# A change to a kernel

A Trainium2 kernel in raw Bass. Each change is traced through the code before it is run; then its result is given, and at the end why.

## The inputs

The reference program's inputs, by name, type and shape:

~~~text
L0_attn_a_x: float32 [16, 256, 128]
L0_attn_a_Wq: float32 [128, 128]
L0_attn_a_bq: float32 [128]
L0_attn_a_Wk: float32 [128, 128]
L0_attn_a_bk: float32 [128]
L0_attn_a_Wv: float32 [128, 128]
L0_attn_a_bv: float32 [128]
L0_attn_a_W1: float32 [128, 128]
L0_attn_a_b1: float32 [128]
L0_attn_a_W2: float32 [512, 128]
L0_attn_a_b2: float32 [512]
L0_attn_a_W3: float32 [128, 512]
L0_attn_a_b3: float32 [128]
L0_attn_b_Wq: float32 [128, 128]
L0_attn_b_bq: float32 [128]
L0_attn_b_Wk: float32 [2, 128, 128]
L0_attn_b_bk: float32 [2, 128]
L0_attn_b_Wv: float32 [2, 128, 128]
L0_attn_b_bv: float32 [2, 128]
L0_attn_b_Wo: float32 [128, 128]
L0_attn_b_bo: float32 [128]
L0_attn_b_ln_g: float32 [128]
L0_attn_b_ln_b: float32 [128]
L0_ffn_router_w: float32 [8, 128]
L0_ffn_w1: float32 [8, 512, 128]
L0_ffn_w2: float32 [8, 128, 512]
L1_attn_a_in_proj_w: float32 [512, 128]
L1_attn_a_conv_w: float32 [256, 1, 4]
L1_attn_a_x_proj_w: float32 [96, 256]
L1_attn_a_dt_proj_w: float32 [256, 64]
L1_attn_a_dt_proj_b: float32 [256]
L1_attn_a_A_log: float32 [256, 16]
L1_attn_a_D: float32 [256]
L1_attn_a_out_proj_w: float32 [128, 256]
L1_attn_b_W_qkv: float32 [128, 384]
L1_attn_b_W_proj: float32 [128, 128]
L1_attn_b_b_proj: float32 [128]
L1_attn_b_lambda_q1: float32 [4]
L1_attn_b_lambda_k1: float32 [4]
L1_attn_b_lambda_q2: float32 [4]
L1_attn_b_lambda_k2: float32 [4]
L1_attn_b_subln_w: float32 [8]
L1_ffn_Wg: float32 [128, 8]
L1_ffn_W1: float32 [8, 128, 256]
L1_ffn_W2: float32 [8, 256, 128]
L2_attn_a_W_in: float32 [512, 128]
L2_attn_a_W_x: float32 [34, 256]
L2_attn_a_W_dt: float32 [256, 1]
L2_attn_a_b_dt: float32 [256]
L2_attn_a_A_log: float32 [256, 16]
L2_attn_a_B_bias: float32 [16]
L2_attn_a_C_bias: float32 [16]
L2_attn_a_B_norm_w: float32 [16]
L2_attn_a_C_norm_w: float32 [16]
L2_attn_a_rope_freqs: float32 [8]
L2_attn_a_D: float32 [256]
L2_attn_a_W_out: float32 [128, 256]
L2_attn_b_W_Q: float32 [128, 1024]
L2_attn_b_W_K: float32 [128, 1024]
L2_attn_b_W_V: float32 [128, 1024]
L2_attn_b_gn_weight: float32 [128]
L2_attn_b_gn_bias: float32 [128]
L2_ffn_signatures_raw: float32 [64, 128]
L2_ffn_knot_values: float32 [8]
L2_ffn_temperature: float32 [1]
L2_ffn_compress_w1: float32 [128, 32]
L2_ffn_compress_b1: float32 [32]
L2_ffn_compress_w2: float32 [32, 2]
L2_ffn_compress_b2: float32 [2]
L2_ffn_spline_w1: float32 [64, 2, 16]
L2_ffn_spline_b1: float32 [64, 16]
L2_ffn_spline_w2: float32 [64, 16, 1]
L2_ffn_spline_b2: float32 [64, 1]
L2_ffn_directions: float32 [64, 128]
L2_ffn_norm_gamma: float32 [128]
L2_ffn_norm_beta: float32 [128]
L2_ffn_output_scale: float32 [1]
L3_attn_a_q_w: float32 [128, 128]
L3_attn_a_kv_w: float32 [16, 128]
L3_attn_a_proj_w: float32 [128, 128]
L3_attn_a_proj_b: float32 [128]
L3_attn_b_Wq: float32 [128, 128]
L3_attn_b_bq: float32 [128]
L3_attn_b_Wk: float32 [128, 128]
L3_attn_b_bk: float32 [128]
L3_attn_b_Wv: float32 [128, 128]
L3_attn_b_bv: float32 [128]
L3_attn_b_Wo: float32 [128, 128]
L3_attn_b_bo: float32 [128]
L3_attn_b_g1: float32 [128]
L3_attn_b_be1: float32 [128]
L3_attn_b_W1: float32 [128, 512]
L3_attn_b_b1: float32 [512]
L3_attn_b_W2: float32 [512, 128]
L3_attn_b_b2: float32 [128]
L3_attn_b_g2: float32 [128]
L3_attn_b_be2: float32 [128]
L3_ffn_router_w: float32 [8, 128]
L3_ffn_router_b: float32 [8]
L3_ffn_w1: float32 [8, 1024, 128]
L3_ffn_b1: float32 [8, 1024]
L3_ffn_w2: float32 [8, 128, 512]
L3_ffn_b2: float32 [8, 128]
~~~

## The kernel

This version passes the check below. Parts that the changes do not touch are left out, as marked.

~~~python
from contextlib import ExitStack
import numpy as np
import concourse.bass as bass
from concourse import mybir
F32 = mybir.dt.float32
BF16 = mybir.dt.bfloat16
U32 = mybir.dt.uint32
I32 = mybir.dt.int32
ALU = mybir.AluOpType
ACT = mybir.ActivationFunctionType
AX = mybir.AxisListType
P = 128
# ... lines 13 to 16 left out
GROUP = GT * P
GROUPS = TILES // GT
# ... lines 19 to 30 left out
    def sb(self, name, shape, dt=F32):
        return self.stack.enter_context(self.nc.sbuf_tensor(f"{self.name}_{name}", shape, dt))
# ... lines 33 to 60 left out
def load_all(nc, k, weights):
    NT, NC = 64, 8
    NS = NC + NT
    with Scope(nc, "load") as s:
# ... lines 65 to 84 left out
        def _(dve):
            nc.vector.memset(k.PICK[:], 0.0).then_inc(cleared, 1)
            nc.vector.memset(k.ones[:], 1.0)
# ... lines 88 to 255 left out
def keep_best_two(nc, dve, s, values, best, early, keep):
# ... lines 257 to 260 left out
    weight = early[:].rearrange("p (a e) -> p a e", a=1).to_broadcast([P, TILES, 8])
    def per_tile(buf):
        return buf[:].rearrange("p (t a) -> p t a", a=1).to_broadcast([P, TILES, 8])
# ... lines 264 to 280 left out
def softmax8(nc, k, name, top2_first, bias=None):
    with Scope(nc, name) as s:
# ... lines 283 to 290 left out
        def per_tile(ap):
            return ap.rearrange("p (t a) -> p t a", a=1).to_broadcast([P, TILES, 8])
        @block.vector
        def _(dve):
            if bias is not None:
                nc.vector.tensor_tensor(logits, logits, bias[:].rearrange("p (a e) -> p a e", a=1)
                                        .to_broadcast([P, TILES, 8]), ALU.add)
# ... lines 298 to 322 left out
def sparse_experts(nc, k, name, consts, choices, up_chunks, chunks, gated=False):
# ... lines 324 to 328 left out
    before, carry, carry8, steps, tile_no = (consts[f"c_{n}"] for n in ("before", "carry16", "carry8", "steps", "tile_no"))
    with Scope(nc, name) as s:
# ... lines 331 to 382 left out
        def _(dve):
# ... lines 384 to 390 left out
            counts = incl[:].rearrange("p h e t -> p (h e) t")[:, :, HT - 1:HT].to_broadcast([P, 16, HT])
            nc.vector.tensor_tensor(reach[:], counts, steps[:].rearrange("p (a n) -> p a n", a=1).to_broadcast([P, 16, HT]), ALU.is_gt)
# ... lines 393 to 404 left out
            nc.vector.tensor_tensor(by_expert, by_expert, base[:].rearrange("p (n a) -> p n a", a=1).to_broadcast([P, 16, HT]), ALU.add)
# ... lines 406 to 420 left out
            last_tile = ends[:].rearrange("p (h a e) -> p h a e", h=2, a=1)[:, :, :, 0:7].to_broadcast([P, 2, NH, 7])
            nc.vector.tensor_tensor(own[:], last_tile, tile_no[:, 0:NH].rearrange("p (h j e) -> p h j e", h=1, e=1).to_broadcast([P, 2, NH, 7]), ALU.is_le)
# ... lines 423 to 427 left out
            if choices == 2:
                for c, chosen in enumerate((low, high)):
                    nc.vector.tensor_tensor(hit[:], by_token, half_of(chosen[:]).rearrange("p h (t a) -> p h t a", a=1).to_broadcast([P, 2, HT, 8]), ALU.is_equal)
# ... lines 431 to 442 left out
            def shift(j):
# ... lines 444 to 446 left out
                for n, (to, came) in enumerate(((shifted_b, up_b), (shifted_a, up))):
                    bias = biases[:, bass.ds(first + (1 - n) * chunks, chunks)].rearrange("p (c a) -> p c a", a=1).to_broadcast([P, chunks, P])
# ... lines 449 to 517 left out
        def _(pool):
            if gated:
                nc.gpsimd.tensor_tensor(spread[:],
                                        k.bufs["L3_ffn_b2"][:].rearrange("p (a d) -> p a d", a=1).to_broadcast([P, HT, D]),
                                        k.bufs["c_own_tile"][:].rearrange("p (t a) -> p t a", a=1).to_broadcast([P, HT, D]),
# ... lines 523 to 560 left out
        def _(pe):
# ... lines 562 to 564 left out
            nc.tensor.matmul(ranks[1], k.ones[:], mask[:].rearrange("p h e t -> p (h e t)"), start=True, stop=True).then_inc(ranked, 1)
# ... lines 566 to 632 left out
def claim_by_capacity(nc, k, name):
    cap = TOKENS // 8
    BITS = 30
    with Scope(nc, name) as s:
        before, carry, weight = s.sb("before", [P, P]), s.sb("carry", [P, 8 * TILES]), s.sb("weight", [P, 8, TILES])
# ... lines 638 to 640 left out
        turned, same, lines = s.sb("turned", [P, 256]), s.sb("same", [P, P]), s.sb("lines", [8, P])
# ... lines 642 to 651 left out
        def over_tiles(ap):
            return ap.rearrange("p (e a) -> p e a", a=1).to_broadcast([P, 8, TILES])
        def over_experts(ap):
            return ap.rearrange("p (a t) -> p a t", a=1).to_broadcast([P, 8, TILES])
# ... lines 656 to 664 left out
        def _(dve):
# ... lines 666 to 673 left out
            for n in range(BITS // 2):
                nc.vector.tensor_tensor(cand[:], best[:].bitcast(U32).to_broadcast([P, 4]), bits[:, n, :], ALU.bitwise_or)
# ... lines 676 to 684 left out
            nc.vector.tensor_copy(lines[:], best[0:8, 0:1].to_broadcast([8, P])).then_inc(lined, 1)
# ... lines 686 to 732 left out
        def _(pe):
# ... lines 734 to 744 left out
            nc.tensor.matmul(total[:], k.ones[:], count[:], start=True, stop=True)
            nc.tensor.matmul(ties_before[:], before[:], ties, start=True, stop=True)
            nc.tensor.matmul(ties_tile[:], k.ones[:], ties, start=True, stop=True).then_inc(ranked, 1)
# ... lines 748 to 761 left out
def per_row(ap, n):
    return ap.rearrange("p (m a) -> p m a", a=1).to_broadcast([P, ap.shape[1], n])
def l0_attn_a(nc, k, name):
    PAIRS = BATCH // 2
    with Scope(nc, name) as s:
# ... lines 767 to 797 left out
        def _(pe):
# ... lines 799 to 815 left out
            def mix(u, m):
                since(pe, mixed, u - m)
                pe.wait_ge(exped, u + 1)
                for kt in range(TPB):
                    nc.tensor.matmul(den_ps[m], k.ones[:], e[m][:, kt, :], start=(kt == 0), stop=(kt == TPB - 1))
# ... lines 821 to 914 left out
        def _(dve):
            def add_bias(u, m):
                dve.wait_ge(projected, u + 1)
                nc.vector.tensor_tensor(qkv[m][:], proj[:, :, 0:3 * D],
                                        w["L0a_bqkv"][:].rearrange("p (a n) -> p a n", a=1).to_broadcast([P, TPB, 3 * D]), ALU.add).then_inc(biased, 1)
# ... lines 920 to 960 left out
def l0_attn_b(nc, k, name):
    QK = 3 * D
    HD = 8
    PAIRS = BATCH // 2
    with Scope(nc, name) as s:
# ... lines 966 to 976 left out
        on, ont = s.two("on", [P, TPB, D]), s.two("ont", [P, SEQ])
# ... lines 978 to 1096 left out
        def _(dve):
            def add_bias(u, m):
# ... lines 1099 to 1101 left out
                nc.vector.tensor_tensor(z[m][:, :, 4 * D:5 * D], proj_v[:, :, 0:D],
                                        w["L0b_b"][:, 4 * D:5 * D].rearrange("p (a d) -> p a d", a=1).to_broadcast([P, TPB, D]),
# ... lines 1104 to 1165 left out
def l3_attn_b(nc, k, name):
    HD, CH = 8, 4
    PAIRS = BATCH // 2
    with Scope(nc, name) as s:
# ... lines 1170 to 1181 left out
        rows, at, hid = s.two("rows", [P, TPB, D]), s.two("at", [P, SEQ]), s.two("hid", [P, CH, SEQ])
# ... lines 1183 to 1346 left out
        def _(dve):
            def over_tiles(ap):
                return ap.rearrange("p (a n) -> p a n", a=1).to_broadcast([P, TPB, ap.shape[1]])
# ... lines 1350 to 1417 left out
def l3_attn_a(nc, k, name):
    H, HD, WIN = 16, 8, 32
# ... lines 1420 to 1422 left out
    with Scope(nc, name) as s:
# ... lines 1424 to 1568 left out
        def _(dve):
# ... lines 1570 to 1590 left out
            def keep_v(u, m):
                dve.wait_ge(v_up, u + 1)
                blocks = w["c_blocks32x8"][:].rearrange("p (a n) -> p a n", a=1).to_broadcast([P, WPG, HB * HD])
# ... lines 1594 to 1613 left out
ED, CHH, NST = 256, 2, 16
class StateScan:
# ... lines 1616 to 1633 left out
    def pe_spread(self, pe, g, par, n):
        if n == 0:
            pe.wait_ge(self.split_ready, g + 1)
        self.nc.tensor.matmul(self.spread[:], self.pick[:, n:n + 1].to_broadcast([96, P]),
# ... lines 1638 to 1642 left out
    def sp_rows(self, sp, g, bc_ready):
# ... lines 1644 to 1649 left out
        for n in range(NST):
            if g > 0 or n >= 4:
                sp.wait_ge(self.hc_ready, g * (2 * NST) + 2 * (n - 3))
            sp.dma_start(self.c_rows[n % 4], self.c_kept[g % 2][n:n + 1, :].to_broadcast([P, GROUP])).then_inc(self.c_landed[n % 4], 16)
# ... lines 1654 to 1701 left out
    def dve_input(self, dve, g, par, n):
        dve.wait_ge(self.spread_ready, g * NST + (n + 1))
        b = self.spread[:].rearrange("p (a t) -> p a t", a=1).to_broadcast([P, CHH, GROUP])
# ... lines 1705 to 1721 left out
def l1_attn_a(nc, k, name):
    R, TAPS = 64, 4
    with Scope(nc, name) as s:
# ... lines 1725 to 1730 left out
        F = R + 2 * NST
# ... lines 1732 to 1738 left out
        aux = s.ps("aux", [P, 2, GROUP])
# ... lines 1740 to 1752 left out
        def _(pe):
            def project_in(q, j, ready):
                for i in range(CHH):
                    last = nc.tensor.matmul(aux[:, i, :], w["L1a_win"][:, (j + i) * P:(j + i + 1) * P],
# ... lines 1757 to 1764 left out
            def convolve(q, first, count):
                if first == 0:
                    pe.wait_ge(padded_ready, q + 1)
                for piece in range(first, first + count):
                    i, j = divmod(piece, TAPS)
                    last = nc.tensor.matmul(aux[:, i, :].rearrange("p (b t) -> p b t", b=BPG), taps[:, i, j, :], padded[:, i, :, j:j + SEQ],
# ... lines 1771 to 1773 left out
            def project_bc(q):
                pe.wait_ge(xc_ready, q + 1)
                for i in range(CHH):
                    last = nc.tensor.matmul(aux[0:F, 0, :], w["L1a_wx"][:, i * F:(i + 1) * F], flat_xc(q, i), start=(i == 0), stop=(i == 1))
                last.then_inc(bc_up, 1)
            def project_dt(q):
                pe.wait_ge(bc_ready, q + 1)
                since(pe, added, q - 1)
                for i in range(CHH):
                    last = nc.tensor.matmul(aux[:, i, :], w["L1a_wdt"][:, i * P:(i + 1) * P], dt[:], start=True, stop=True)
                last.then_inc(dt_up, 1)
            def project_out(q):
                pe.wait_ge(scan.y_ready, q + 1)
                for i in range(CHH):
                    for t in range(GT):
                        last = nc.tensor.matmul(aux[:, 1, t * P:(t + 1) * P], y[:, i, t * P:(t + 1) * P], w["L1a_wout"][:, i * D:(i + 1) * D],
# ... lines 1790 to 1864 left out
        def _(act):
            def pad(q):
                act.wait_ge(x_up, q + 1)
                since(act, conv_up, q)
                nc.scalar.copy(padded[:, :, :, TAPS - 1:], aux[:].rearrange("p i (b t) -> p i b t", b=BPG)).then_inc(padded_ready, 1)
            def keep_z(q):
                act.wait_ge(z_up, q + 1)
                since(act, scan.y_ready, q - 1)
                nc.scalar.copy(z[q % 2][:], aux[:]).then_inc(z_kept, 1)
            def gate_x(q):
# ... lines 1875 to 1877 left out
                nc.scalar.activation(xc[q % 2][:], aux[:].rearrange("p i (b t) -> p i b t", b=BPG), ACT.Silu).then_inc(xc_ready, 1)
# ... lines 1879 to 1881 left out
            def keep_bc(q):
                act.wait_ge(bc_up, q + 1)
                nc.scalar.copy(dt[:], aux[0:R, 0, :])
                since(act, scan.c_saved, 16 * q)
                nc.scalar.copy(scan.rest[0:2 * NST, :], aux[R:F, 0, :]).then_inc(bc_ready, 1)
            def sizes(q):
                act.wait_ge(dt_up, q + 1)
                since(act, delta_ready, q)
                for i in range(CHH):
                    nc.scalar.activation(soft[:, i, :], aux[:, i, :], ACT.Abs, bias=w["L1a_bdt"][:, i:i + 1])
            def positives(q):
                for i in range(CHH):
                    last = nc.scalar.activation(raw[:, i, :], aux[:, i, :], ACT.Relu, bias=w["L1a_bdt"][:, i:i + 1])
# ... lines 1895 to 1907 left out
            sizes(0)
# ... lines 1909 to 1913 left out
            for g in range(GROUPS):
                late = 2 if g == 0 else 0
                for n in range(NST):
                    if n == 0:
                        act.wait_ge(delta_ready, g + 1)
                    scan.act_state(act, g, g % 2, n, g == 0)
                    if n == (4 if g == 0 else 1):
                        if g + 1 < GROUPS:
                            gate_x(g + 1)
                        gate_z(g)
                    if g + 1 < GROUPS:
                        if n == (6 if g == 0 else 3):
                            keep_bc(g + 1)
                        if n == 6 + late:
                            sizes(g + 1)
                            positives(g + 1)
                        if n == 7 + late:
                            log_term(g + 1)
                        if n == 8 + late:
                            keep_z(g + 1)
                    if g + 2 < GROUPS:
                        if n == 10 + late:
                            pad(g + 2)
        @block.vector
        def _(dve):
            def make_delta(q):
                dve.wait_ge(soft_ready, q + 1)
                nc.vector.tensor_tensor(delta[q % 2][:], raw[:], soft[:], ALU.add).then_inc(delta_ready, 1)
                dve.drain()
                nc.vector.tensor_tensor(dx[q % 2][:], delta[q % 2][:], xc[q % 2][:].rearrange("p i b t -> p i (b t)"), ALU.mult)
                dve.drain()
            def gate_y(q):
                dve.wait_ge(scan.added_up, (q + 1) * NST)
                dve.wait_ge(z_ready, q + 1)
                nc.vector.tensor_tensor(y[:], scan.y_ps[:], z[q % 2][:], ALU.mult).then_inc(scan.y_ready, 1)
            def add_out(q):
                dve.wait_ge(out_ready, q + 1)
                x = k.X[:, q * GT:(q + 1) * GT, :]
                nc.vector.tensor_tensor(x, x, aux[:, 1, :].rearrange("p (t d) -> p t d", d=D), ALU.add).then_inc(added, 1)
            dve.wait_ge(a_exp, 1)
            nc.vector.tensor_scalar(a[:], a[:], -1.0, None, ALU.mult).then_inc(a_ready, 1)
            dve.wait_ge(loaded, 16 * len(names))
            dve.wait_ge(cleared, 1)
            for i in range(CHH):
                for j in range(TAPS):
                    nc.vector.tensor_scalar(taps[:, i, j, :], k.ident[:], w["L1a_conv"][:, i * TAPS + j:i * TAPS + j + 1], None, ALU.mult)
                last = nc.vector.tensor_scalar(direct[:, i, :], k.ident[:], w["L1a_d"][:, i:i + 1], None, ALU.mult)
            last.then_inc(diag_ready, 1)
            nc.vector.memset(scan.da[:, :, :, 0:1], 0.0)
            make_delta(0)
            for g in range(GROUPS):
                scan.dve_input(dve, g, g % 2, 0)
                for n in range(NST):
                    scan.dve_state(dve, g, g % 2, n, g == 0)
                    if g > 0:
                        if n == 1:
                            gate_y(g - 1)
                        if n == 4:
                            add_out(g - 1)
                        if n == 6:
                            take_stats(nc, dve, k, (g - 1) * GT, GT)
                    if g + 1 < GROUPS and n == (10 if g == 0 else 8):
                        make_delta(g + 1)
            gate_y(GROUPS - 1)
            add_out(GROUPS - 1)
            take_stats(nc, dve, k, (GROUPS - 1) * GT, GT)
def l2_attn_a(nc, k, name):
    RMS_EPS, A_FLOOR = float(np.finfo(np.float32).eps), 1e-4
    HALF_TURN, TURN = float(np.pi), 2 * float(np.pi)
    TURN_HI = 6.28125
    TURN_LO = TURN - TURN_HI
    ROUND = 1.5 * 2.0 ** 23
    BC, DT, LAM = 2 * NST, 32, 64
    F = LAM + 1
    with Scope(nc, name) as s:
        names = [("L2a_win", [P, 4 * P]), ("L2a_wx", [P, CHH * F]), ("L2a_bdt", [P, CHH]), ("L2a_alog", [P, CHH * NST]),
                 ("L2a_d", [P, CHH]), ("L2a_wout", [P, CHH * D]), ("L2a_bias", [F, 1]), ("L2a_norm", [BC, 1]), ("L2a_freq", [2 * BC, 1]),
                 ("c_phase", [2 * BC, 1]), ("c_mean16", [BC, P]), ("c_quarter_turn", [BC, BC]), ("c_not_first", [2 * BC, GROUP]),
                 ("c_pick", [96, 2 * NST])]
        w = {n: s.sb(n, shape) for n, shape in names}
        wdt = s.sb("wdt", [DT + 1, ED])
        loaded = s.sem("loaded")
        layer_norm(nc, k, name + "_ln", loads=[(w[n][:], k.dram[n], loaded) for n, _ in names] + \
# ... lines 1997 to 2007 stand in the diff
        cum, ang, turns = s.sb("cum", [2 * BC, GROUP]), s.sb("ang", [2 * BC, GROUP]), s.sb("turns", [2 * BC, GROUP])
        sine, cosine = s.sb("sine", [BC, GROUP]), s.sb("cosine", [BC, GROUP])
        raw = s.sb("raw", [P, CHH, GROUP])
        cb = vt[0:NST, :]
        ahead = s.sb("ahead", [P, CHH, BPG, SEQ])
        y = s.sb("y", [P, CHH, GROUP])
        aux = s.ps("aux", [P, 2, GROUP])
        scan = StateScan(nc, k, s, delta, dx, a)
        bc = scan.rest[0:BC, :]
        consts_exp, consts_ready, cleared, diag_ready = (s.sem(n) for n in ("consts_exp", "consts_ready", "cleared", "diag_ready"))
        x_up, xp_ready, z_up, z_kept, z_ready = (s.sem(n) for n in ("x_up", "xp_ready", "z_up", "z_kept", "z_ready"))
        ssm_up, ssm_ready, dt_up, dt_read, soft_ready = (s.sem(n) for n in ("ssm_up", "ssm_ready", "dt_up", "dt_read", "soft_ready"))
        mean_up, root_ready, v_ready, turned, vt_ready = (s.sem(n) for n in ("mean_up", "root_ready", "v_ready", "turned", "vt_ready"))
        delta_ready, sum_up, cum_ready, ang_ready, sin_ready = (s.sem(n) for n in ("delta_ready", "sum_up", "cum_ready", "ang_ready", "sin_ready"))
        lam_ready, lam_up, lam_read, dx_ready, pick_ready = (s.sem(n) for n in ("lam_ready", "lam_up", "lam_read", "dx_ready", "pick_ready"))
        bc_ready, c_up, cb_ready, cb_up, corrected = (s.sem(n) for n in ("bc_ready", "c_up", "cb_ready", "cb_up", "corrected"))
        out_ready, added = s.sem("out_ready"), s.sem("added")
        block = s.block()
        n_loads = len(names) + 1
        def since(engine, sem, count):
            if count > 0:
                engine.wait_ge(sem, count)
        @block.tensor
        def _(pe):
            def project_in(q, j, ready):
                for i in range(CHH):
                    last = nc.tensor.matmul(aux[:, i, :], w["L2a_win"][:, (j + i) * P:(j + i + 1) * P],
                                            k.XNT[:, q * GROUP:(q + 1) * GROUP], start=True, stop=True)
                last.then_inc(ready, 1)
            def project_x(q):
                since(pe, cum_ready, q)
                since(pe, vt_ready, q)
                project_in(q, 0, x_up)
            def project_ssm(q):
                pe.wait_ge(xp_ready, q + 1)
                for i in range(CHH):
                    last = nc.tensor.matmul(aux[0:F, 1, :], w["L2a_wx"][:, i * F:(i + 1) * F], xp[q % 2][:, i, :], start=(i == 0), stop=(i == 1))
                last.then_inc(ssm_up, 1)
            def project_z(q):
                pe.wait_ge(lam_read, q + 1)
                pe.wait_ge(ssm_ready, min(q + 2, GROUPS))
                project_in(q, 2, z_up)
            def project_dt(q):
                since(pe, z_kept, q)
                pe.wait_ge(ssm_ready, q + 1)
                for i in range(CHH):
                    last = nc.tensor.matmul(aux[:, i, :], wdt[DT:DT + 1, i * P:(i + 1) * P], ssm[DT:DT + 1, :], start=True, stop=True)
                last.then_inc(dt_up, 1)
            def spread_mean(q):
                pe.wait_ge(dt_read, q + 1)
                nc.tensor.matmul(aux[:, 1, :], w["c_mean16"][:], vsq, start=True, stop=True).then_inc(mean_up, 1)
            def sum_delta(q):
                pe.wait_ge(delta_ready, q + 1)
                since(pe, corrected, q)
                for i in range(CHH):
                    last = nc.tensor.matmul(aux[0:2 * BC, 0, :], k.ones[:, 0:2 * BC], delta[q % 2][:, i, :], start=(i == 0), stop=(i == 1))
                last.then_inc(sum_up, 1)
            def turn_v(q):
                pe.wait_ge(v_ready, q + 1)
                since(pe, added, q - 1)
                nc.tensor.matmul(aux[0:BC, 1, :], w["c_quarter_turn"][:], v[:], start=True, stop=True).then_inc(turned, 1)
# ... lines 2069 to 2076 stand in the diff
                if q + 1 < GROUPS:
                    pe.wait_ge(dt_read, q + 2)
                nc.tensor.matmul(aux[0:P - NST, 0, :], k.ident[0:BC, NST:P], bc, start=True, stop=True).then_inc(c_up, 1)
            def sum_cb(q):
                pe.wait_ge(cb_ready, q + 1)
                nc.tensor.matmul(aux[:, 0, :], k.ones[0:NST, :], cb, start=True, stop=True).then_inc(cb_up, 1)
            def take_correction(q):
                pe.wait_ge(corrected, q + 1)
                for i in range(CHH):
                    nc.tensor.matmul(scan.y_ps[:, i, :], minus[:], size[:, i, :], start=False, stop=False)
            def add_direct(q):
                for i in range(CHH):
                    nc.tensor.matmul(scan.y_ps[:, i, :], direct[:, i, :], xp[q % 2][:, i, :], start=False, stop=False)
            def project_out(q):
                pe.wait_ge(scan.y_ready, q + 1)
                pe.wait_ge(root_ready, min(q + 3, GROUPS))
                for i in range(CHH):
                    for t in range(GT):
                        last = nc.tensor.matmul(aux[:, 1, t * P:(t + 1) * P], y[:, i, t * P:(t + 1) * P], w["L2a_wout"][:, i * D:(i + 1) * D],
                                                start=(i == 0 and t == 0), stop=(i == 1), skip_group_check=True)
                last.then_inc(out_ready, 1)
            def between(g, n):
                q, r = g + 1, g + 2
                if n == 0:
                    sum_cb(g)
                if n == 1 and g > 0:
                    project_out(g - 1)
                if n == 4:
                    take_correction(g)
                if n == 6:
                    add_direct(g)
                if q < GROUPS:
                    if n == 2:
                        sum_delta(q)
                    if n == 3:
                        turn_v(q)
                    if n == 5 and r < GROUPS:
                        project_x(r)
                    if n == 8:
                        spread_lam(q)
                    if n == 9 and r < GROUPS:
# ... lines 2118 to 2126 stand in the diff
            pe.wait_ge(loaded, 16 * n_loads)
            project_x(0)
            project_ssm(0)
            project_dt(0)
            spread_mean(0)
            sum_delta(0)
            turn_v(0)
            project_x(1)
            pe.wait_ge(diag_ready, 1)
            spread_lam(0)
            project_ssm(1)
            project_z(0)
            project_dt(1)
            pe.wait_ge(pick_ready, 1)
            scan.pe_spread(pe, 0, 0, 0)
            spread_mean(1)
            move_c(0)
            scan.pe_rows_free(pe, 0, 0)
            scan.pe_spread(pe, 0, 0, 1)
            for g in range(GROUPS):
                for n in range(NST):
                    scan.pe_state(pe, g, g % 2, n, g == 0, g + 1 == GROUPS, lambda: between(g, n))
            project_out(GROUPS - 1)
        @block.sync
        def _(sp):
            for g in range(GROUPS):
                scan.sp_rows(sp, g, bc_ready)
# ... lines 2154 to 2159 stand in the diff
            for g in range(GROUPS):
                for n in range(NST):
                    scan.pool_state(pool, g, n, g == 0)
        @block.scalar
        def _(act):
            def log_table():
                nc.scalar.preload_act_table_set("natural_log_exp_and_others")
            def gate_x(q):
                act.wait_ge(x_up, q + 1)
                since(act, scan.added_up, (q - 2) * NST + 7)
                since(act, dx_ready, q - 1)
                nc.scalar.activation(xp[q % 2][:], aux[:], ACT.Silu).then_inc(xp_ready, 1)
            def gate_z(q):
                nc.scalar.activation(z[q % 2][:], z[q % 2][:], ACT.Silu).then_inc(z_ready, 1)
            def sines(q):
                nc.scalar.preload_act_table_set("silu_and_others")
                act.wait_ge(ang_ready, q + 1)
                since(act, bc_ready, q)
                nc.scalar.activation(sine[:], ang[0:BC, :], ACT.Sin)
                nc.scalar.activation(cosine[:], ang[BC:2 * BC, :], ACT.Sin).then_inc(sin_ready, 1)
                since(act, lam_up, q)
                nc.scalar.activation(lam[LAM:F, :], ssm[LAM:F, :], ACT.Tanh, scale=0.5).then_inc(lam_ready, 1)
            def keep_ssm(q):
                act.wait_ge(ssm_up, q + 1)
                nc.scalar.activation(vsq, aux[0:BC, 1, :], ACT.Square, bias=w["L2a_bias"][0:BC, :])
                nc.scalar.activation(ssm[:], aux[0:F, 1, :], ACT.Identity, bias=w["L2a_bias"][:]).then_inc(ssm_ready, 1)
            def keep_z(q):
                act.wait_ge(z_up, q + 1)
                since(act, scan.y_ready, q - 1)
                nc.scalar.copy(z[q % 2][:], aux[:]).then_inc(z_kept, 1)
            def sizes(q):
                act.wait_ge(dt_up, q + 1)
                since(act, dx_ready, q)
                since(act, delta_ready, q)
                for i in range(CHH):
                    nc.scalar.activation(size[:, i, :], aux[:, i, :], ACT.Abs, bias=w["L2a_bdt"][:, i:i + 1])
                for i in range(CHH):
                    last = nc.scalar.activation(raw[:, i, :], aux[:, i, :], ACT.Relu, bias=w["L2a_bdt"][:, i:i + 1])
                last.then_inc(dt_read, 1)
                act.drain()
            def log_term(q):
                nc.scalar.activation(size, size, ACT.Exp, scale=-1.0)
                act.drain()
                nc.scalar.activation(size, size, ACT.Ln, bias=1.0).then_inc(soft_ready, 1)
            def root(q):
                act.wait_ge(mean_up, q + 1)
                since(act, v_ready, q)
                nc.scalar.activation(rinv[:], aux[0:BC, 1, :], ACT.Ln, bias=RMS_EPS)
                act.drain()
                nc.scalar.activation(rinv[:], rinv[:], ACT.Exp, scale=-0.5).then_inc(root_ready, 1)
            def keep_vt(q):
                act.wait_ge(turned, q + 1)
                since(act, cb_up, q)
                nc.scalar.copy(vt[:], aux[0:BC, 1, :]).then_inc(vt_ready, 1)
            act.wait_ge(loaded, 16 * n_loads)
            log_table()
            nc.scalar.activation(a[:], w["L2a_alog"][:], ACT.Exp)
            act.wait_ge(cleared, 2)
            nc.scalar.activation(fsoft[:], fsoft[:], ACT.Exp)
            act.drain()
            nc.scalar.activation(fsoft[:], fsoft[:], ACT.Ln, bias=1.0).then_inc(consts_exp, 1)
            gate_x(0)
            log_table()
            keep_ssm(0)
            sizes(0)
            root(0)
            log_term(0)
            keep_vt(0)
            sines(0)
            gate_x(1)
            log_table()
            keep_ssm(1)
            keep_z(0)
            sizes(1)
            log_term(1)
            act.wait_ge(consts_ready, 1)
            act.wait_ge(delta_ready, 1)
            for g in range(GROUPS):
                q, r = g + 1, g + 2
                for n in range(NST):
                    scan.act_state(act, g, g % 2, n, g == 0)
                    if n == 6 and q < GROUPS:
                        sines(q)
                        log_table()
                    if n == 8:
                        nc.scalar.preload_act_table_set("silu_and_others")
                        if r < GROUPS:
                            gate_x(r)
                        gate_z(g)
                        log_table()
                    if q < GROUPS:
                        if n == 0:
# ... lines 2252 to 2265 stand in the diff
            def make_delta(q):
                dve.wait_ge(soft_ready, q + 1)
                nc.vector.tensor_tensor(delta[q % 2][:], raw[:], size, ALU.add).then_inc(delta_ready, 1)
            def normalise_v(q):
                dve.wait_ge(root_ready, q + 1)
                nc.vector.scalar_tensor_tensor(out=v[:], in0=ssm[0:BC, :], scalar=w["L2a_norm"][:], in1=rinv[:], op0=ALU.mult, op1=ALU.mult).then_inc(v_ready, 1)
            def sum_up_delta(q):
                dve.wait_ge(sum_up, q + 1)
                nc.vector.tensor_tensor_scan(cum[:], w["c_not_first"][:], aux[0:2 * BC, 0, :], 0.0, ALU.mult, ALU.add).then_inc(cum_ready, 1)
            def angles(q):
                since(dve, sin_ready, q)
                dve.drain()
                nc.vector.tensor_scalar(ang[:], cum[:], freq[:], w["c_phase"][:], ALU.mult, ALU.add)
                dve.drain()
                nc.vector.tensor_scalar(turns[:], ang[:], 1.0 / TURN, ROUND, ALU.mult, ALU.add)
                dve.drain()
                nc.vector.tensor_scalar(turns[:], turns[:], -ROUND, None, ALU.add)
                dve.drain()
                nc.vector.scalar_tensor_tensor(out=ang[:], in0=turns[:], scalar=-TURN_HI, in1=ang[:], op0=ALU.mult, op1=ALU.add)
                dve.drain()
                nc.vector.scalar_tensor_tensor(out=ang[:], in0=turns[:], scalar=-TURN_LO, in1=ang[:], op0=ALU.mult, op1=ALU.add)
                dve.drain()
                nc.vector.tensor_scalar(ang[:], ang[:], 3.1415925, -3.1415925, ALU.min, ALU.max).then_inc(ang_ready, 1)
            def turn_bc(q):
                dve.wait_ge(vt_ready, q + 1)
                dve.wait_ge(sin_ready, q + 1)
                nc.vector.tensor_tensor(vt[:], vt[:], sine[:], ALU.mult)
                nc.vector.tensor_tensor(v[:], v[:], cosine[:], ALU.mult)
                dve.drain()
                since(dve, scan.c_saved, 16 * q)
                nc.vector.tensor_tensor(bc, v[:], vt[:], ALU.add).then_inc(bc_ready, 1)
                scan.dve_split(dve, q % 2)
            def split_delta(q):
                dve.wait_ge(lam_up, q + 1)
                dve.drain()
                nc.vector.tensor_tensor(raw[:], delta[q % 2][:], aux[:, 0:1, :].to_broadcast([P, CHH, GROUP]), ALU.mult).then_inc(lam_read, 1)
                dve.drain()
                by_seq = [b[:].rearrange("p i (b t) -> p (i b) t", b=BPG) for b in (delta[q % 2], raw)]
                nc.vector.tensor_tensor(ahead[:].rearrange("p i b t -> p (i b) t")[:, :, 0:SEQ - 1],
                                        by_seq[0][:, :, 1:SEQ], by_seq[1][:, :, 1:SEQ], ALU.subtract)
                nc.vector.tensor_copy(by_seq[1][:, :, 0:1], by_seq[0][:, :, 0:1])
                dve.drain()
            def make_dx(q):
                ahead_x = ahead[:].rearrange("p i b t -> p i (b t)")
                nc.vector.tensor_tensor(dx[q % 2][:], raw[:], ahead_x, ALU.add)
                dve.drain()
                nc.vector.tensor_tensor(dx[q % 2][:], dx[q % 2][:], xp[q % 2][:], ALU.mult)
                nc.vector.tensor_tensor(soft, ahead_x, xp[q % 2][:], ALU.mult).then_inc(dx_ready, 1)
                dve.drain()
            def multiply_cb(q):
                dve.wait_ge(c_up, q + 1)
                nc.vector.tensor_tensor(cb, scan.rest[0:NST, :], aux[0:NST, 0, :], ALU.mult).then_inc(cb_ready, 1)
            def correct(q):
                dve.wait_ge(cb_up, q + 1)
                nc.vector.tensor_tensor(size, soft, aux[:, 0:1, :].to_broadcast([P, CHH, GROUP]), ALU.mult).then_inc(corrected, 1)
            def gate_y(q):
                dve.wait_ge(scan.added_up, (q + 1) * NST)
                dve.wait_ge(z_ready, q + 1)
                nc.vector.tensor_tensor(y[:], scan.y_ps[:], z[q % 2][:], ALU.mult).then_inc(scan.y_ready, 1)
            def add_out(q):
                dve.wait_ge(out_ready, q + 1)
                x = k.X[:, q * GT:(q + 1) * GT, :]
                nc.vector.tensor_tensor(x, x, aux[:, 1, :].rearrange("p (t d) -> p t d", d=D), ALU.add).then_inc(added, 1)
            dve.wait_ge(loaded, 16 * n_loads)
            nc.vector.scalar_tensor_tensor(out=fsoft[:], in0=w["L2a_freq"][:], scalar=-1.0, in1=w["L2a_freq"][:],
                                           op0=ALU.mult, op1=ALU.min).then_inc(cleared, 1)
            for i in range(CHH):
                nc.vector.tensor_scalar(direct[:, i, :], k.ident[:], w["L2a_d"][:, i:i + 1], None, ALU.mult)
            nc.vector.tensor_scalar(minus[:], k.ident[:], -1.0, None, ALU.mult).then_inc(diag_ready, 1)
            dve.wait_ge(consts_exp, 1)
            nc.vector.tensor_scalar(a[:], a[:], -1.0, -A_FLOOR, ALU.mult, ALU.min)
            nc.vector.scalar_tensor_tensor(out=freq[:], in0=w["L2a_freq"][:], scalar=0.0, in1=fsoft[:], op0=ALU.max, op1=ALU.add)
            dve.drain()
            nc.vector.tensor_scalar(freq[:], freq[:], 1.0 / ED, None, ALU.mult).then_inc(consts_ready, 1)
            dve.drain()
            nc.vector.memset(scan.da[:, :, :, 0:1], 0.0)
            dve.wait_ge(cleared, 2)
            normalise_v(0)
            make_delta(0)
            sum_up_delta(0)
# ... lines 2346 to 2384 left out
def l2_attn_b(nc, k, name):
# ... lines 2386 to 2392 left out
    with Scope(nc, name) as s:
# ... lines 2394 to 2537 left out
        def _(dve):
            def twice(ap):
                return ap.rearrange("p (a n) -> p a n", a=1).to_broadcast([ap.shape[0], 2, ap.shape[1]])
            def over_tiles(ap):
                return ap[:].rearrange("p (a n) -> p a n", a=1).to_broadcast([P, GT, D])
# ... lines 2543 to 2620 left out
def l2_ffn(nc, k, name):
# ... lines 2622 to 2624 left out
    with Scope(nc, name + "_pick") as s:
# ... lines 2626 to 2628 left out
        at = s.sb("at", [P, TILES * NS])
# ... lines 2630 to 2650 left out
        def _(dve):
# ... lines 2652 to 2670 left out
            def first_largest(vals, n, first, out):
                def spread(ap):
                    return ap.rearrange("p (t a) -> p t a", a=1).to_broadcast([P, TILES, n])
# ... lines 2674 to 2677 left out
                nc.vector.tensor_tensor(out, out, first[:].rearrange("p (a n) -> p a n", a=1).to_broadcast([P, TILES, n]), ALU.mult)
# ... lines 2679 to 2685 left out
            def over_cluster(ap):
                return ap.rearrange("p t (c a) -> p (t c) a", a=1).to_broadcast([P, TILES * NC, 8])
            gq = gates[:, :, NC:NS].rearrange("p t (c n) -> p t c n", n=8)
            qq = q[:].rearrange("p t (c n) -> p t c n", n=8)
            own4 = own[:].rearrange("p t (c a) -> p t c a", a=1).to_broadcast([P, TILES, NC, 8])
# ... lines 2691 to 2700 left out
    with Scope(nc, name + "_mix") as s:
# ... lines 2702 to 2704 left out
        RING = 4
        picked, pt, hid = ([s.sb(f"{n}{i}", shape) for i in range(RING)] for n, shape in
                                 (("picked", [P, TPB * NT]), ("pt", [P, P]), ("hid", [CH, SEQ])))
# ... lines 2708 to 2727 left out
        def _(pe):
            pe.wait_ge(loaded, 16 * len(names))
            pe.wait_ge(table_ready, 1)
            with pe.Fori(0, BATCH // RING) as turn:
                for pair in ((0, 1), (2, 3)):
                    for m in pair:
                        u = turn * RING + m
                        pe.wait_ge(picked_ready, u + 1)
                        nc.tensor.transpose(pt_ps[m][:, 0:P], picked[m][:], k.ident[:])
# ... lines 2737 to 2752 left out
        def _(act):
            act.wait_ge(loaded, 16 * len(names))
            act.sem_inc(rows_used, 2)
            with act.Fori(0, BATCH // RING) as turn:
                for pair in ((0, 1), (2, 3)):
                    act.wait_ge(rows_used, turn * 2 + (pair[0] // 2 + 1))
                    for m in pair:
                        u = turn * RING + m
                        nc.scalar.copy(picked[m][:].rearrange("p (t n) -> p t n", n=NT), k.PICK[:, bass.ds(u * TPB, TPB), :]).then_inc(picked_ready, 1)
# ... lines 2762 to 2788 left out
        def _(dve):
            def over_tiles(ap):
                return ap[:].rearrange("p (a n) -> p a n", a=1).to_broadcast([P, PT, D])
            def mix(turn, half):
# ... lines 2793 to 2797 left out
                nc.vector.tensor_tensor(a[:], weights, comp2[half][:].rearrange("p t (j g) -> p t j g", g=1).to_broadcast([P, PT, 2, G2]), ALU.mult)
# ... lines 2799 to 2844 left out
def l1_attn_b(nc, k, name):
    H, HD, VD, VC = 16, 4, 8, 32
    UNITS, RING, ROWS, NG = 2 * BATCH, 4, 36, 4
# ... lines 2848 to 2852 left out
    with Scope(nc, name) as s:
# ... lines 2854 to 2858 left out
        lam, sub, prod = s.sb("lam", [P, 2]), s.sb("sub", [P, D]), s.sb("prod", [P, 2, HD])
# ... lines 2860 to 3094 left out
        def _(act):
            act.wait_ge(consts_ready, 1)
            nc.scalar.activation(lam[:], lam[:], ACT.Exp).then_inc(exped, 1)
# ... lines 3098 to 3154 left out
        def _(pool):
# ... lines 3156 to 3163 left out
            def split_tops(turn, n):
                pool.wait_ge(t_neg_ready, turn * RING + (n + 1))
                halves = lambda buf: buf.rearrange("h (t q) -> h t q", t=TPB)
                once = k.ones[0:H, :].rearrange("h (t q) -> h t q", t=1).to_broadcast([H, TPB, P])
# ... lines 3168 to 3174 left out
            def subtract_maps(b, par):
# ... lines 3176 to 3180 left out
                nc.gpsimd.tensor_scalar(att[:, 1, :, :], att[:, 1, :, :], lam[:, 0:1], None, ALU.mult)
# ... lines 3182 to 3185 left out
            def norm_heads(b):
# ... lines 3187 to 3192 left out
                nc.gpsimd.tensor_tensor(by_tile, by_tile, sub[:].rearrange("p (a n) -> p a n", a=1).to_broadcast([P, TPB, D]), ALU.mult).then_inc(o_ready, 1)
# ... lines 3194 to 3214 left out
        def _(dve):
# ... lines 3216 to 3225 left out
            nc.vector.tensor_scalar(sub[:].rearrange("p (h d) -> p h d", h=H),
                                    w["L1b_sub"][:].rearrange("p (a d) -> p a d", a=1).to_broadcast([P, H, VD]),
# ... lines 3228 to 3231 left out
            nc.vector.tensor_reduce(lam[:], prod[:], AX.X, ALU.add).then_inc(consts_ready, 1)
            dve.wait_ge(exped, 1)
            nc.vector.tensor_tensor(lam[:, 0:1], lam[:, 1:2], lam[:, 0:1], ALU.subtract)
            dve.drain()
            nc.vector.tensor_scalar(lam[:, 0:1], lam[:, 0:1], -LAMBDA_INIT, None, ALU.add).then_inc(consts_ready, 1)
# ... lines 3237 to 3280 left out
def layouts(inp):
# ... lines 3282 to 3296 left out
    o["c_before"] = np.triu(np.ones((P, P), np.float32), 1)
# ... lines 3298 to 3326 left out
    o["c_blocks32x8"] = np.kron(np.eye(4, dtype=np.float32), np.ones((32, 8), np.float32))
# ... lines 3328 to 3337 left out
    both = lambda n: np.concatenate([a[f"L2_attn_a_{c}_{n}"][even_odd] for c in "BC"]).reshape(32, 1)
# ... lines 3339 to 3344 left out
    o["c_mean16"] = np.tile(np.kron(np.eye(2, dtype=np.float32), np.ones((16, 16), np.float32) / 16), (1, 4))
# ... lines 3346 to 3371 left out
    o["c_same_expert"] = np.kron(np.ones((16, 16), np.float32), np.eye(8, dtype=np.float32))
# ... lines 3373 to 3378 left out
    o["c_heads8"] = np.kron(np.eye(16, dtype=np.float32), np.ones((8, 8), np.float32))
# ... lines 3380 to 3403 left out
def build(nc, dram, out, plan):
    k = Core(nc, dram)
    with k.stack:
# ... lines 3407 to 3412 left out
        k.ones = k.keep("ones", [P, P])
# ... lines 3414 to 3457 left out
~~~

## The check

Each version is built for the chip and then run in the instruction-level simulator with its race detector on. The run must end, and the outputs must be finite and agree with the reference within bounds. A version can fail by a data race, a semaphore race, a deadlock, NaN or inf, wrong values, a read of memory that it has not written, or a refusal by the build. The simulator fills memory that was never written with NaN and refuses most reads of bytes that still belong to an earlier tile.

## Change 1, to the kernel above

~~~diff
--- before.py
+++ after.py
@@ -1997,11 +1997,11 @@
             [(wdt[DT:DT + 1, :], k.dram["L2a_wdt"], loaded)])
         a, freq, fsoft = s.sb("a", [P, CHH * NST]), s.sb("freq", [2 * BC, 1]), s.sb("fsoft", [2 * BC, 1])
         direct, minus = s.sb("direct", [P, CHH, P]), s.sb("minus", [P, P])
-        half_row = s.sb("half_row", [F, P])
+        half_row = s.sb("half_row", [F + 1, P])
         ssm = s.sb("ssm", [F, GROUP])
         picked, logits = flat(k.PICK[:]), flat(k.LOG[:])
         size = picked[:, 0:CHH * GROUP].rearrange("p (i t) -> p i t", i=CHH)
-        vsq, lam = picked[0:BC, CHH * GROUP:(CHH + 1) * GROUP], picked[0:F, CHH * GROUP:(CHH + 1) * GROUP]
+        vsq, lam = picked[0:BC, CHH * GROUP:(CHH + 1) * GROUP], picked[0:F + 1, CHH * GROUP:(CHH + 1) * GROUP]
         soft = logits[:, 2 * GROUP:(2 + CHH) * GROUP].rearrange("p (i t) -> p i t", i=CHH)
         xp, z, delta, dx = [[s.sb(f"{n}{i}", [P, CHH, GROUP]) for i in range(2)] for n in ("xp", "z", "delta", "dx")]
         v, rinv, vt = (s.sb(n, [BC, GROUP]) for n in ("v", "rinv", "vt"))
@@ -2069,8 +2069,7 @@
             def spread_lam(q):
                 pe.wait_ge(xp_ready, min(q + 2, GROUPS))
                 pe.wait_ge(lam_ready, q + 1)
-                nc.tensor.matmul(aux[:, 0, :], half_row[LAM:LAM + 1, :], k.ones[LAM:LAM + 1, 0:1].to_broadcast([1, GROUP]), start=True, stop=False)
-                nc.tensor.matmul(aux[:, 0, :], half_row[LAM:LAM + 1, :], lam[LAM:LAM + 1, :], start=False, stop=True).then_inc(lam_up, 1)
+                nc.tensor.matmul(aux[:, 0, :], half_row[LAM:LAM + 2, :], lam[LAM:LAM + 2, :], start=True, stop=True).then_inc(lam_up, 1)
             def move_c(q):
                 pe.wait_ge(bc_ready, q + 1)
                 pe.wait_ge(z_kept, q + 1)
@@ -2118,9 +2117,9 @@
                         project_ssm(r)
                     if n == 10:
                         project_z(q)
-                    if n == 12 and r < GROUPS:
+                    if n == 11 and r < GROUPS:
                         project_dt(r)
-                    if n == 14:
+                    if n == 13:
                         if r < GROUPS:
                             spread_mean(r)
                         move_c(q)
@@ -2154,6 +2153,9 @@
         @block.gpsimd
         def _(pool):
             nc.gpsimd.memset(ahead[:, :, :, SEQ - 1:SEQ], 0.0)
+            pool.drain()
+            nc.gpsimd.memset(lam[LAM:LAM + 2, :], 1.0)
+            pool.drain()
             nc.gpsimd.memset(half_row[:], 0.5).then_inc(cleared, 1)
             pool.wait_ge(loaded, 16 * n_loads)
             nc.gpsimd.tensor_copy(scan.pick[:], w["c_pick"][:]).then_inc(pick_ready, 1)
@@ -2252,14 +2254,14 @@
                             root(q)
                         if n == 5:
                             keep_vt(q)
-                        if n == 12:
+                        if n == 11:
                             keep_z(q)
                     if r < GROUPS:
-                        if n == 11:
+                        if n == 10:
                             keep_ssm(r)
+                        if n == 12:
+                            sizes(r)
                         if n == 14:
-                            sizes(r)
-                        if n == 15:
                             log_term(r)
         @block.vector
         def _(dve):
~~~

### Trace

1. The diff, hunk by hunk.
- Hunk 1: `half_row` grows from [65, 128] to [66, 128]. `lam` grows from `picked[0:65, 2G:3G]` to `picked[0:66, 2G:3G]` (G = GROUP, CHH = 2). `vsq` is `picked[0:32, 2G:3G]` and `size` is columns 0:2G, both unchanged.
- Hunk 2: in `spread_lam`, two matmuls with K=1 become one with K=2 over partitions 64:66 into `aux[:, 0, :]`, with `lam_up` on it.
- Hunk 3: on PE, `project_dt(r)` moves from n=12 to 11, and `spread_mean(r)` and `move_c(q)` move from 14 to 13.
- Hunk 4: on Pool, a drain, `memset(lam[64:66], 1.0)` and a drain are added before the `half_row` memset that increments `cleared`.
- Hunk 5: on ACT, `keep_z(q)` moves from 12 to 11, `keep_ssm(r)` from 11 to 10, `sizes(r)` from 14 to 12, and `log_term(r)` from 15 to 14.

2. Value of the merged matmul. Before: 0.5·1 + 0.5·lam[64]. After: 0.5·lam[64] + 0.5·lam[65]. F = 65, so `activation(lam[LAM:F, :], ...Tanh)` writes row 64 only. Does anything overwrite row 65? `vsq` covers rows 0:32 and `size` covers other columns. The printed uses of PICK in this scope never touch row 65 of columns 2G:3G, so it stays 1.0 for every q and the sum is the same. `start=True, stop=True` is a complete group of one.

3. Legality. Both operands start at partition 64 with 2 rows, and the output starts at partition 0. The Trainium skill, TensorE: Matmul & The Clock Gate, requires the row tile position to match the operands' start partition at 0/32/64/96, and 64 fits. The Pool memset targets SBUF, fp32, from partition 64. `half_row` keeps 512 bytes per partition, so space does not grow.

4. Is the Pool memset ordered before ACT's Tanh write of row 64? The chain is memset, `pool.drain()`, then the `half_row` memset with `then_inc(cleared, 1)`. `cleared` gets exactly two increments, one from Pool and one from DVE's `fsoft` op. `act.wait_ge(cleared, 2)` needs both and precedes `sines(0)`. The PE read waits `lam_ready >= 1`, incremented by that Tanh, so row 65 and all 66 rows of `half_row` are written before the read. PICK's writers in earlier layers are separated by scope code that is left out; PICK is a `k` buffer already aliased here as `size` and `vsq`.

5. New PE order for group g (q=g+1, r=g+2): n8 `spread_lam(q)`, n9 `project_ssm(r)`, n10 `project_z(q)`, n11 `project_dt(r)`, n13 `spread_mean(r)`, `move_c(q)`. The relative order is unchanged. New ACT order: n6 `sines(q)`, n8 `gate_x(r)`, `gate_z(g)`, n10 `keep_ssm(r)`, n11 `keep_z(q)`, n12 `sizes(r)`, n14 `log_term(r)`. This order is unchanged too. What changes is only the interleaving with the scan steps.

6. `aux` ordering, run for g=0 (q=1, r=2).
- `project_ssm(2)` increments `ssm_up` to 3; `keep_ssm(2)` waits 3 and raises `ssm_ready` to 3.
- `project_z(1)` waits `lam_read >= 2` and `ssm_ready >= 3`, then raises `z_up` to 2.
- `keep_z(1)` waits `z_up >= 2` and raises `z_kept` to 2.
- `project_dt(2)` waits `z_kept >= 2`, so both `aux` halves have been read; `dt_up` becomes 3.
- `sizes(2)` waits `dt_up >= 3`, `dx_ready >= 2`, `delta_ready >= 2`; `dt_read` becomes 3.
- `spread_mean(2)` waits `dt_read >= 3`; `move_c(1)` waits `bc_ready >= 2`, `z_kept >= 2`, `dt_read >= 3`.
All of these are explicit waits and independent of n. A middle trip shifts every count by g. On g = GROUPS−2, r is out of range: `project_z(q)` waits `min(q+2, GROUPS)` = GROUPS, reached in the previous group, and `move_c(q)` skips the `dt_read` wait. The last group runs none of the moved calls.

7. Does `sizes(r)` at n=12 overwrite `size` or `raw` while they are still read? `size` is read by `make_delta(q)` (covered by `delta_ready >= r`) and by PE's `take_correction(g)` at n=4. That matmul precedes `project_dt(r)` on PE. The Trainium skill, PSUM — Partial Sum Buffer, states that matmuls start and complete in program order, so `dt_up` covers it. `correct(g)` writes `size` before `take_correction(g)` through `corrected`. `raw` is read by the first op of `make_dx(q)`, followed by a drain and then the `dx_ready` increment that `sizes` waits on. The next write, `correct(q)`, waits `cb_up`, which comes after `move_c(q)` and thus after `dt_read`. Its order against `log_term(r)` and `make_delta(r)` depends on the DVE loop, which is left out; `log_term` moving earlier only widens that margin.

8. Does `keep_ssm(r)` at n=10 overwrite `ssm` or `vsq` early? Readers of `ssm`: the Tanh of `sines(q)`, `project_dt(q)` and `normalise_v(q)`. The Tanh increments `lam_ready`, which `spread_lam(q)` waits for ahead of `project_ssm(r)`, so `ssm_up` covers it. `project_dt(q)` and `spread_mean(q)` (reader of `vsq`) are earlier matmuls on PE. `turn_v(q)` waits `v_ready >= q+1` at n=3, which covers `normalise_v(q)`. No reader is left open.

9. `keep_z(q)` at n=11 writes `z[q % 2]`, last read by `gate_y(q−2)`; `since(act, scan.y_ready, q - 1)` is that wait. `gate_z(g)` at n=8 uses the other parity.

10. Can the shift deadlock against the scan? Pair each producer slot with its consumer slot.
- PE n9 to ACT n10 (was n11); PE n10 waits for that ACT call, and in the old code it waited for ACT n11.
- PE n10 to ACT n11 (was 12); PE n11 waits for ACT n11 (old: PE 12 on ACT 12).
- PE n11 to ACT n12 (old: 12 to 14); PE n13 waits for ACT n12 (old: 14 on 14).
The pattern "PE slot 10 waits for ACT slot 11" held before, so ACT can pass `act_state(11)` while PE stands in `between(g, 10)`: a lead of at least one step. New consumers on ACT stand one step after their producer, which that lead allows, and no PE wait reaches further ahead than before.
- `sizes(r)` at ACT 12 needs `dx_ready >= r` from DVE's `make_dx(q)`, and `move_c(q)` at PE 13 needs `turn_bc(q)`. `make_dx(q)` uses `raw` from `split_delta(q)`, whose `lam_read` PE already needs at n=10. `turn_bc(q)` depends on `sines(q)` at ACT 6. The DVE slots of these calls and the `act_state`, `pe_state` and `dve_state` bodies are left out.

11. Weighing. No printed line shows a fault. The data hazards of the moved calls are closed by waits that do not depend on the slot. The riskiest new access is the Pool write of `lam[64:66]` against ACT's Tanh and the PE read, closed by `pool.drain()` before the `cleared` increment and `act.wait_ge(cleared, 2)`. The residual risk is a cycle through the unprinted DVE slot of `make_dx(q)`. The forecast is a pass.

Verdict before the run: it passes the check (chance of passing: 77 in 100).

### Result

The version passed the check. It also gave the right result on a Trainium2 chip.

## Why change 1 passed

A near version failed with a data race:

~~~text
RaceCondition: Serialization hazard (Pool instruction with Q7 core 4 writing SBUF partitions 64-79 then Pool instruction with Q7 core 0 writing SBUF partitions 64-79): the earlier instruction is Pool instruction #1002 and engine Pool is only synchronized with Pool instructions through #1001 when the current instruction issues; two Q7 cores both reading, or both writing, the same 16 SBUF partitions at the same time can corrupt data and hang the Pool engine (seen on trn2 hardware). Make the Pool engine wait for the earlier instruction's completion before it issues the current one.
Earlier instruction:
[cut]
~~~

From that version to this one:

~~~diff
--- before.py
+++ after.py
@@ -2154,5 +2154,7 @@
         def _(pool):
             nc.gpsimd.memset(ahead[:, :, :, SEQ - 1:SEQ], 0.0)
+            pool.drain()
             nc.gpsimd.memset(lam[LAM:LAM + 2, :], 1.0)
+            pool.drain()
             nc.gpsimd.memset(half_row[:], 0.5).then_inc(cleared, 1)
             pool.wait_ge(loaded, 16 * n_loads)
~~~

The weakest place was the Pool prologue, where `memset(lam[LAM:LAM + 2, :], 1.0)` writes partitions 64 and 65 between two memsets that also cover them: `ahead` (128 partitions) before it and `half_row` (66 partitions) after it.

The deciding rule comes from the message: two Q7 cores both writing the same 16 SBUF partitions at once can corrupt data and hang Pool, so the later instruction must wait for the earlier to complete. The rule concerns partitions, not bytes; these are three separate buffers.

In the near version core 4 wrote partitions 64-79 first and core 0 second. The part of the message shown names no buffers. The likely pair is the `ahead` memset, then the `lam` memset, which starts at partition 64 and so likely runs on core 0. The first `pool.drain()` separates that pair; the second separates `lam` from `half_row`. A version with one drain: not run. In the original kernel both memsets start at partition 0, so likely one core wrote partitions 64-79 both times.

The Trainium skill, GPSIMD Engine Reference, states that consecutive Pool instructions are no barrier between cores. The chip run gave the right result.

The trace in hindsight. The pass was reached without the real risk. Step 4 credited the second `pool.drain()` for putting the `lam` write under `cleared`, but never set the new memset against its Pool neighbours `ahead` and `half_row`; the first drain, likely the one that removes the reported hazard, went unexamined, and step 11 ranked another risk first. Steps 2, 6, 7 and 8 closed the value and the moved calls correctly.

Steps 4, 7 and 10 rested on left-out lines: scope separation of PICK, the DVE loop, and the scan bodies. The result settles that the earlier slots form no cycle through `make_dx(q)` or `turn_bc(q)` and that row 65 stays 1.0.

To carry over. When a Pool instruction is added whose operand starts at a partition other than 0, compare its 16-partition blocks with those of the Pool instructions before and after it, even in unrelated buffers, and look for a drain or completion wait on each side.
